# Token cross-attention with residual, top-8 slot routing, GRU, slot attention

A Trainium2 kernel in raw Bass, and a series of changes to it. Each change is traced through the code, then its result is given.

The kernel handles 8 batches of 512 tokens as 32 tiles of 128 tokens, and its main loop runs 46 software-pipelined steps in which each engine works on tiles at different stages. In a step `pe` forms scores, context and transposes in eight PSUM banks, the vector engine does statistics, softmax pieces and top-8 routing, `act` does exponentials, tanh and gelu, and `pool` does residual sums and scale factors. Routed tokens are summed into 64 slots per batch, which pass through a GRU and slot attention before the output tiles are formed and stored. Buffers and banks are placed by hand and many are reused, and explicit semaphores with counted waits are all that orders the five instruction streams.

## The inputs

The reference program's inputs, by name, type and shape:

~~~text
x: float32 [8, 512, 512]
ctx_1024: float32 [8, 512, 512]
condB_pt: float32 [8]
_lenS2: int32 [8]
L0_xcond_W_a: float32 [512, 512]
L0_xcond_W_c: float32 [512, 1024]
L0_ffn_slot_init: float32 [64, 512]
L0_ffn_w1: float32 [1024, 256]
L0_ffn_b1: float32 [256]
L0_ffn_w2: float32 [256, 64]
L0_ffn_b2: float32 [64]
L0_ffn_tau: float32 [1]
L0_ffn_Wih: float32 [1536, 512]
L0_ffn_Whh: float32 [1536, 512]
L0_ffn_bih: float32 [1536]
L0_ffn_bhh: float32 [1536]
L0_ffn_wq: float32 [512, 128]
L0_ffn_bq: float32 [128]
L0_ffn_wk: float32 [512, 128]
L0_ffn_bk: float32 [128]
L0_ffn_wv: float32 [512, 512]
L0_ffn_bv: float32 [512]
L0_ffn_ln_g: float32 [512]
L0_ffn_ln_b: float32 [512]
L0_ffn_wvp: float32 [512, 512]
L0_ffn_bvp: float32 [512]
L0_ffn_wo: float32 [512, 512]
L0_ffn_bo: float32 [512]
~~~

## The kernel

This version passes the check below. Parts that the changes do not touch are left out, as marked.

~~~python
from contextlib import ExitStack
import concourse.bass as bass
from concourse import mybir
import numpy as np
F32, F32R, I32 = mybir.dt.float32, mybir.dt.float32r, mybir.dt.int32
ALU, ACT, AX = mybir.AluOpType, mybir.ActivationFunctionType, mybir.AxisListType
P = 128
NB, T, D = 8, 512, 512
KC = D // P
TPB = T // P
NT = NB * TPB
NPAIR = NB // 2
NS, TOPK = 64, 8
DQ, DH = D // 4, D // 2
HC = DH // P
GC = 3 * KC
REACH = 16.0
DEV = 128.0
WIN = 34
UNI, WS = WIN, WIN + 2
WG = 3
NG = -(-NB // WG)
WP = WG * WS
MASKED = 1.0e30
EPS = 1e-5
VECS = (("b1", HC), ("bih", GC), ("bhh", GC), ("bq", 1), ("bk", 1), ("ln_g", KC), ("ln_b", KC), ("bvp", KC))
SLOTS = NB * NS
HALF = D // 2
XW = HALF + 2
HT = T // 2
W1_STEP = [[TPB * (b + 1) + n for n in range(2 * HC)] for b in range(NB)]
GELU_STEP = [TPB * b + 7 for b in range(NB)]
LOGIT_STEP = [TPB * b + 8 for b in range(NB - 1)] + [TPB * NB + 5]
TOPK_STEP = [TPB * b + 9 for b in range(NB - 1)] + [TPB * NB + 5]
SLOT_STEP = [TPB * b + 12 for b in range(NB)]
STEPS = SLOT_STEP[-1] + TPB + 1
BIAS_STEP, GATES_STEP, GATES_A = KC, KC, 4
EB = NB - 2
EP, EN, LN = EB // 2, EB * NS, (NB - EB) * NS
EARLY_AT = [TPB * NB + 4 + (2 * i) // 3 for i in range(GC)]
RZ_AT = [EARLY_AT[3 * c + 1] for c in range(KC)]
N_AT = [EARLY_AT[3 * c + 2] + 1 for c in range(KC)]
NEW_AT = [n + 1 for n in N_AT]
STEPS = max(STEPS, NEW_AT[-1] + 1)
def wait(eng, sem, value):
    if value > 0:
        eng.wait_ge(sem, value)
def live(t, lo=0, hi=NT):
    return lo <= t < hi
def program(nc, d):
# ... lines 51 to 53 left out
    cursor = {}
    def region(name, start):
        cursor[name] = start
    def place(name, shape, dt, where):
        size = int(np.prod(shape[1:])) * 4
        at = cursor[where]
        cursor[where] = -(-(at + size) // 32) * 32
        return nc.alloc_sbuf_tensor_at(name, shape, dt, offset=at)
    region("x", base)
    X = place("X", [P, NT, 2, XW], F32, "x")
# ... lines 64 to 103 left out
    persist_start = cursor["a2"]
    def at_of(name):
        return nc_at[name]
    nc_at = {"xhT": a2_start, "xh": early_end - 2 * D * 4, "h1T": early_end, "w1": early_end + HC * T * 4,
# ... lines 108 to 118 left out
    V = place("V", [P, NPAIR, D], F32, "b2")
# ... lines 120 to 147 left out
    SV = place("SV", [P, NPAIR, D], F32, "c4")
# ... lines 149 to 164 left out
    def small(name, cols, dt=F32, rows=P):
        return place(name, [rows, cols], dt, "keep")
# ... lines 167 to 187 left out
    def early(name, cols, dt=F32, rows=P):
        return place(name, [rows, cols], dt, "early2")
# ... lines 190 to 206 left out
    EW_hi = place("EW_hi", [WP, NG, D], F32R, "ew")
    EW_lo = place("EW_lo", [WP, NG, D], F32R, "ew")
    encf = place("encf", [P, TPB, P], F32, "ew")
    region("ew", cursor["ew"])
    ridx = place("ridx", [1, NB * WS], F32, "ew")
    assert cursor["ew"] <= persist_start + NPAIR * TPB * P * 4 + KC * SLOTS * 4
    region("c2", at_of("xhT"))
    OST = 8
    ost = place("ost", [P, OST, D], F32, "c2")
    region("c7", at_of("xT") + 2 * SLOTS * 4)
    stage = place("stage", [P, 2, TPB, P], F32, "c7")
    BANK = 512
    psum = ctx.enter_context(nc.psum_tensor("psum", [P, 8 * BANK], F32))
    banks = [psum[:, i * BANK:(i + 1) * BANK] for i in range(8)]
    trS, trX, OA, OB, H0, H1, LG, SI = banks
    HB = (H0, H1)
    CB = (OA, H0, H1, SI)
    RING = (OA, OB, trX)
    LATE, YB, VB = (H0, H1, SI), (H1, SI), (OB, LG)
    SC = BANK - HALF - WS
    OUT = psum[:, 3 * BANK - HALF:3 * BANK + HALF]
    ATC = TPB * NS
    def tile_x(t):
        return X[:, t, :, 0:HALF]
    def halves(a):
        return a.rearrange("p (h n) -> p h n", h=2)
    def dev_of(t):
        return X[:, t, 0, HALF + 1:HALF + 2]
    sems = {}
    def S(name):
        if name not in sems:
            sems[name] = ctx.enter_context(nc.semaphore("s_" + name))
        return sems[name]
    def bc(ap, n, axis):
        shape = list(ap.shape)
        return ap.unsqueeze(axis).broadcast_to(shape[:axis] + [n] + shape[axis:])
    def late(buf):
        return buf[:, 0, :].rearrange("p (c b s) -> p c b s", c=KC, s=NS)
    def mm3(pe, out, w_hi, w_lo, m_hi, m_lo, start, stop):
        pe.matmul(out, w_hi, m_hi, start=start, stop=False)
        pe.matmul(out, w_lo, m_hi, start=False, stop=False)
        return pe.matmul(out, w_hi, m_lo, start=False, stop=stop)
# ... lines 249 to 251 left out
    def chunks(name, lo=0, n=KC):
        return d[name][lo * P:(lo + n) * P, :].rearrange("(c p) n -> p c n", p=P)
    block = ctx.enter_context(nc.Block())
    @block.sync
    def _(sp):
        def x_load(t):
            sp.dma_start(tile_x(t), x_v[:, t, :, :]).then_inc(S(f"x_in{t % 4}"), 16)
        def xT_load(t):
            sp.dma_start(xT[:, t % 4, :, :], xT_v[:, :, t * P:(t + 1) * P]).then_inc(S(f"xT_in{t % 4}"), 16)
        for dst, src in ((win[:, :], d["win"]), (winrow[:, :], d["winrow"]), (leni[:, :], d["len"])):
            sp.dma_start(dst, src).then_inc(S("in_win"), 16)
# ... lines 263 to 266 left out
        sp.dma_start(Wc1T[:, :, :], chunks("WcT")).then_inc(S("in_wc1"), 16)
        sp.dma_start(Wc2_raw[:, :, :], chunks("WcT", KC)).then_inc(S("in_wc2"), 16)
        for t in range(1, 4):
            x_load(t)
            xT_load(t)
        sp.dma_start(w1_raw[:, :, :], chunks("w1")).then_inc(S("in_w1"), 16)
        sp.dma_start(w1b[:, :, :], chunks("w1", KC)).then_inc(S("in_w1"), 16)
        sp.dma_start(WvpT[:, :, :], chunks("WvpT")).then_inc(S("in_wo"), 16)
        sp.dma_start(Wo[:, :, :], chunks("wo")).then_inc(S("in_wo"), 16)
# ... lines 276 to 311 left out
        for t in range(NT):
            sp.wait_ge(S("o"), t + 1)
            sp.dma_start(o_v[:, t, :], ost[:, t % OST, :]).then_inc(S(f"out{t % OST}"), 16)
        for i in range(OST):
            sp.wait_ge(S(f"out{i}"), 16 * (NT // OST))
    @block.gpsimd
    def _(pool):
        done = [0]
        def link(ins):
            done[0] += 1
            ins.then_inc(S("scale"), 1)
            pool.wait_ge(S("scale"), done[0])
        pool.memset(ident[:, :], 0.0).then_inc(S("zero"), 1)
        pool.memset(first[:, :].bitcast(F32), 0.0).then_inc(S("zero"), 1)
        pool.memset(half[:, :], 1.0).then_inc(S("zero"), 1)
        pool.memset(ones[:, :], 1.0).then_inc(S("const"), 1)
        pool.memset(neghalf[:, :], -0.5).then_inc(S("const"), 1)
        pool.memset(madd_r[:, :].bitcast(F32), 0.0).then_inc(S("const"), 1)
        pool.memset(cmean[:, :], -1.0 / D).then_inc(S("const"), 1)
        pool.wait_ge(S("zero"), 3)
        pool.affine_select(out=ident[:, :], in_=ident[:, :], compare_op=ALU.not_equal, fill=1.0, base=0,
                           pattern=[[-1, P]], channel_multiplier=1).then_inc(S("ident"), 1)
        pool.memset(first[0:1, :].bitcast(F32), 1.0).then_inc(S("const"), 1)
        pool.affine_select(out=half[:, 0:1], in_=half[:, 0:1], compare_op=ALU.is_gt, fill=0.0, base=NS,
# ... lines 336 to 342 left out
        def keys(b):
            at = slice(b * WS, (b + 1) * WS)
            pool.tensor_copy(GW_hi[:, :, 0:WS], G_hi[:, :, at]).then_inc(S("keys"), 1)
            pool.tensor_copy(GW_lo[:, :, 0:WS], G_lo[:, :, at]).then_inc(S("keys"), 1)
        def scales1(t, n=2):
            pool.wait_ge(S("ag1"), t + n)
            c = slice(t % 4, t % 4 + n)
            wait(pool, S("sd1"), t // 2)
            link(pool.tensor_scalar(ve1[:, 0:n], mr1[:, c, 1], EPS, None, ALU.add))
            link(pool.tensor_tensor(rr1[:, c], ve1[:, 0:n], neghalf[:, 0:n], ALU.pow))
            pool.tensor_tensor(sd1[:, c], ve1[:, 0:n], rr1[:, c], ALU.mult).then_inc(S("sd1"), 1)
        def low_x(t):
            pool.wait_ge(S("hh"), t + 1)
            pool.tensor_tensor(hT_lo[:, t % 2, :, :], xT[:, t % 4, :, :], hT_hi[:, t % 2, :, :].bitcast(F32),
                               ALU.subtract).then_inc(S("hl"), 1)
        def residual(r):
            pool.wait_ge(S("th"), r + 1)
            pool.tensor_tensor(tile_x(r), tile_x(r), halves(th[:, :]), ALU.add).then_inc(S("x2"), 1)
        def scales2(r):
# ... lines 362 to 368 left out
            link(pool.tensor_tensor(mr2[:, 1:2], ve2[:, :], r2all[:, r:r + 1], ALU.mult))
            pool.tensor_copy(X[:, r, :, HALF:XW], bc(mr2[:, :], 2, 1)).then_inc(S("ms2"), 1)
        def step(s):
            r = s - 1
            if live(r):
                residual(r)
            if live(s + 1):
                low_x(s + 1)
            if live(r):
                scales2(r)
            if s % 2 == 0 and live(s + 2):
                scales1(s + 2)
            if s % TPB == TPB - 1 and live(s // TPB + 1, 0, NB):
                pool.wait_ge(S("sc"), s + 1)
                keys(s // TPB + 1)
# ... lines 384 to 389 left out
        for c in range(KC):
            pool.wait_ge(S("gn"), c + 1)
            wait(pool, S("snt"), c - 1)
            pool.tensor_tensor(gd[:, c % 2, 0:EN].rearrange("p (b s) -> p b s", s=NS), bc(slotT[:, c, :], EB, 1),
                               gn[:, c % 2, 0:EN].rearrange("p (b s) -> p b s", s=NS), ALU.subtract).then_inc(S("gd"), 1)
        pool.wait_ge(S("gn"), 2 * KC)
        pool.wait_ge(S("snt"), KC)
        for b in range(NB - EB):
            pool.tensor_tensor(late(gd)[:, :, b, :], slotT[:, :, :], late(gn)[:, :, b, :], ALU.subtract).then_inc(S("gd"), 1)
# ... lines 399 to 408 left out
    def _(v):
        count = {}
        def link(ins, name):
            count[name] = count.get(name, 0) + 1
            ins.then_inc(S(name), 1)
            v.wait_ge(S(name), count[name])
        def stats1(t):
            v.wait_ge(S(f"x_in{t % 4}"), 16 * (t // 4 + 1))
            wait(v, S("ag1"), t)
            link(v.bn_stats(st1[:, :], tile_x(t)), "stat")
            wait(v, S("sd1"), (t - 4) // 2 + 1)
            v.bn_aggr(mr1[:, t % 4, :], st1[:, :]).then_inc(S("ag1"), 1)
# ... lines 421 to 455 left out
        for c in range(KC):
            v.wait_ge(S("encT"), c + 1)
            v.tensor_copy(encWT[:, c, :], banks[c][:, 0:NG * WP]).then_inc(S("encWT"), 1)
        v.wait_ge(S("encWT"), KC)
        v.wait_ge(S("gall"), 1)
        with v.If(f > 0):
            v.sem_inc(S("u_out"), 1)
            with v.Fori(0, NB * KC) as i:
                v.wait_ge(S("u_mm"), i + 1)
                v.tensor_copy(encWT[:, bass.ds(i % KC, 1), bass.ds((i // KC) * WS + UNI, 1)],
                              bc(banks[7][:, 0:1], 1, 1)).then_inc(S("u_out"), 1)
                v.wait_ge(S("u_out"), i + 2)
        v.tensor_copy(flagf[:, :], anyv[:, 0:1]).then_inc(S("u_done"), 1)
# ... lines 469 to 475 left out
        link(v.tensor_reduce(slotmean[:, :], slotT[:, :, :], AX.X, ALU.add), "rt")
        v.tensor_scalar(slotmean[:, :], slotmean[:, :], 1.0 / NS, None, ALU.mult).then_inc(S("slotmean"), 1)
        link(v.tensor_tensor(brz[:, 0:2 * KC], bih[:, 0:2 * KC], bhh[:, 0:2 * KC], ALU.add), "rt")
        link(v.tensor_copy(brz[:, 2 * KC:], bhh[:, 2 * KC:]), "rt")
# ... lines 480 to 497 left out
        v.wait_ge(S("hb_mm"), 1)
        v.tensor_tensor(hb[:, :], trX[:, 0:HC], b1, ALU.add).then_inc(S("hb"), 1)
        v.wait_ge(S("in_w1"), 32)
        link(v.tensor_copy(w1_hi[:, :, :], w1_raw[:, :, :]), "w1s")
        link(v.tensor_tensor(w1_lo[:, :, :], w1_raw[:, :, :], w1_hi[:, :, :].bitcast(F32), ALU.subtract), "w1s")
        g3 = lambda a: a.rearrange("p (j s) -> p j s", s=NS)
        b3 = lambda a: a.rearrange("p (b s) -> p b s", s=NS)
        def early_slots(s):
            if s in RZ_AT:
                c = RZ_AT.index(s)
                w = c % 2
                wait(v, S("snt"), c - 1)
                for gate, (dst, name) in enumerate(((gr, "gr_in"), (gz, "gz_in"))):
                    v.wait_ge(S("gi"), 3 * c + gate + 1)
                    v.tensor_tensor(b3(dst[:, w, 0:EN]), b3(RING[gate][:, 0:EN]),
                                    bc(ghT[:, gate * KC + c, :], EB, 1), ALU.add).then_inc(S(name), 1)
            if s in N_AT:
                c = N_AT.index(s)
                w = c % 2
                v.wait_ge(S("gr"), c + 1)
                link(v.scalar_tensor_tensor(b3(gn[:, w, 0:EN]), b3(gr[:, w, 0:EN]), 1.0, bc(ghT[:, 2 * KC + c, :], EB, 1),
                                            ALU.add, ALU.mult), "zl")
                v.wait_ge(S("gi"), 3 * c + 3)
                v.tensor_tensor(gn[:, w, 0:EN], RING[2][:, 0:EN], gn[:, w, 0:EN], ALU.add).then_inc(S("gn_in"), 1)
            if s in NEW_AT:
                c = NEW_AT.index(s)
                w = c % 2
                v.wait_ge(S("gz"), c + 1)
                v.wait_ge(S("gd"), c + 1)
                link(v.scalar_tensor_tensor(gz[:, w, 0:EN], gz[:, w, 0:EN], 1.0, gd[:, w, 0:EN], ALU.add, ALU.mult), "zl")
                v.scalar_tensor_tensor(SnT[:, c, 0:EN], gz[:, w, 0:EN], 0.5, gn[:, w, 0:EN], ALU.mult, ALU.add).then_inc(S("snt"), 1)
        def extras(s):
            if s == BIAS_STEP + 1:
                v.wait_ge(S("bp_mm"), 1)
                v.tensor_tensor(bpr, H1[32:33, :], bpr, ALU.add).then_inc(S("bp"), 1)
            if s == GATES_STEP + GATES_A:
                v.wait_ge(S("gh_mm"), GATES_A)
                v.tensor_tensor(ghT[:, 0:8, :], g3(SI[:, :]), bc(brz[:, 0:8], NS, 2), ALU.add).then_inc(S("gh"), 1)
            if s == GATES_STEP + GATES_A + 1:
                v.wait_ge(S("gh_mm"), GATES_A + 1)
                link(v.tensor_tensor(ghT[:, 8:12, :], g3(SI[:, 0:256]), bc(brz[:, 8:12], NS, 2), ALU.add), "rt")
                v.tensor_scalar(ghT[:, 8:12, :], ghT[:, 8:12, :], 0.5, None, ALU.mult).then_inc(S("gh"), 1)
        def low_xh(r):
            v.wait_ge(S("xhh"), r + 1)
            dst = slice(r % TPB * P, r % TPB * P + P)
            v.tensor_tensor(xhT_lo[:, :, dst], trX[:, :].rearrange("p (c n) -> p c n", c=KC),
                            xhT_hi[:, :, dst].bitcast(F32), ALU.subtract).then_inc(S("xl"), 1)
        def scores_max(s):
            v.wait_ge(S("sc"), s + 1)
            link(v.tensor_reduce(negmax[:, :], OA[:, SC:SC + WS], AX.X, ALU.max, negate=True), "soft")
            v.wait_ge(S("sd1"), s // 2 + 1)
            v.tensor_tensor(nmr[:, :], negmax[:, :], rr1[:, s % 4:s % 4 + 1], ALU.mult).then_inc(S("nmr"), 1)
        def stats2(r):
            v.wait_ge(S("x2"), r + 1)
            link(v.bn_stats(st2[:, :], tile_x(r)), "stat")
            wait(v, S("ms2"), r)
            v.bn_aggr(mr2[:, :], st2[:, :]).then_inc(S("ag2"), 1)
        def weights_of(s):
            v.wait_ge(S("ex"), s + 1)
            link(v.reciprocal(erec[:, :], esum[:, :]), "soft")
            link(v.tensor_scalar(ev[:, :], e[:, :], erec[:, :], sd1[:, s % 4:s % 4 + 1], ALU.mult, ALU.mult), "soft")
            wait(v, S("at"), s)
            st = stack[:, :].rearrange("p (a n) -> p a n", a=3)
            link(v.tensor_copy(st[:, 0:3:2, :].bitcast(F32R), bc(ev[:, :], 2, 1)), "soft")
            v.tensor_tensor(st[:, 1, :], ev[:, :], st[:, 0, :], ALU.subtract).then_inc(S("al"), 1)
        def logits_out(b):
            v.wait_ge(S("lg"), b + 1)
            v.tensor_tensor(lgs[:, :, :], g3(LG[:, 0:TPB * NS]), bc(b2s[:, :], TPB, 1), ALU.add).then_inc(S("lgs"), 1)
        def topk(b, part):
            if part == 0:
                v.wait_ge(S("lgs"), b + 1)
                for q in range(TPB):
                    v.max(m8[:, q, :], lgs[:, q, :]).then_inc(S("m8"), 1)
            if part == 1:
                v.wait_ge(S("m8"), TPB * (b + 1))
                v.tensor_tensor(lsub[:, :, :], lgs[:, :, :], bc(m8[:, :, 0], NS, 2), ALU.subtract).then_inc(S("ls"), 1)
                for q in range(TPB):
                    v.match_replace(kept[:, q, :], m8[:, q, :], lgs[:, q, :], -3.0e38).then_inc(S("mr"), 1)
            if part == 2:
                par = b % 2
                v.wait_ge(S("ek"), b + 1)
                v.wait_ge(S("mr"), TPB * (b + 1))
                link(v.scalar_tensor_tensor(kept[:, :, :], kept[:, :, :], -2.9e38, lsub[:, :, :], ALU.is_lt, ALU.mult), "top")
                link(v.tensor_reduce(ksum[:, :], kept[:, :, :], AX.X, ALU.add), "top")
                link(v.reciprocal(krec[:, :], ksum[:, :]), "top")
                v.wait_ge(S("rs2"), TPB * (b + 1))
                link(v.tensor_tensor(kr[:, :], krec[:, :], r2all[:, TPB * b:TPB * (b + 1)], ALU.mult), "top")
                wait(v, S("si"), TPB * (b - 2))
                if b // 2 >= 2:
                    v.wait_ge(S("tt"), b // 2 - 1)
                v.tensor_tensor(A2[:, b // 2 % 2, :, par * NS:(par + 1) * NS], kept[:, :, :], bc(kr[:, :], NS, 2),
                                ALU.mult).then_inc(S("a2"), 1)
        def slot_inputs(b):
            v.wait_ge(S("si"), TPB * (b + 1))
            link(v.tensor_scalar(den[:, :], SI[:, HALF + 1:XW], 1e-8, None, ALU.add), "top")
            link(v.reciprocal(rden[:, :], den[:, :]), "top")
            wait(v, S("st"), b)
            v.tensor_scalar(sin[:, :], SI[:, 0:HALF], SI[:, HALF:HALF + 1], rden[:, :],
                            ALU.subtract, ALU.mult).then_inc(S("sin"), 1)
        def step(s):
            extras(s)
            if live(s + 3):
                stats1(s + 3)
            if live(s - 2):
                low_xh(s - 2)
            if s in TOPK_STEP:
                logits_out(TOPK_STEP.index(s))
            if live(s):
                scores_max(s)
            if live(s - 1):
                stats2(s - 1)
            if live(s):
                weights_of(s)
            early_slots(s)
            for b in range(NB):
                for part in range(3):
                    if TOPK_STEP[b] + part == s:
                        topk(b, part)
                if SLOT_STEP[b] + TPB - 1 == s:
                    slot_inputs(b)
        for s in range(STEPS):
            step(s)
        l4 = lambda a: a.rearrange("p (c b s) -> p c b s", c=KC, s=NS)
        for gate, (dst, name) in enumerate(((gr, "gr_in"), (gz, "gz_in"))):
            v.wait_ge(S("gi_late"), gate + 1)
            v.wait_ge(S("snt"), KC)
            for b in range(NB - EB):
                v.tensor_tensor(late(dst)[:, :, b, :], l4(LATE[gate])[:, :, b, :], ghT[:, gate * KC:(gate + 1) * KC, :],
                                ALU.add).then_inc(S(name), 1)
        v.wait_ge(S("gr"), KC + 1)
# ... lines 628 to 633 left out
        def scores(lo, hi, n):
            v.wait_ge(S("ss"), n)
            link(v.scalar_tensor_tensor(sc[:, lo:hi, :], s3(banks[2])[:, lo:hi, :], float(DQ) ** -0.5,
                                        bc(blockmask[:, :], hi - lo, 1), ALU.mult, ALU.add), "soft")
            v.tensor_reduce(nmax4[:, lo:hi], sc[:, lo:hi, :], AX.X, ALU.max, negate=True).then_inc(S("smx"), 1)
        def weights(lo, hi, n):
            v.wait_ge(S("sex"), hi)
            link(v.reciprocal(arec4[:, lo:hi], asum4[:, lo:hi]), "soft")
            v.tensor_tensor(at[:, lo:hi, :], at[:, lo:hi, :], bc(arec4[:, lo:hi], P, 2), ALU.mult).then_inc(S("satt"), 1)
        def weights_turned(lo, hi, n):
            v.wait_ge(S("satT"), n)
            v.tensor_copy(atT[:, lo:hi, :], s3(banks[4])[:, lo:hi, :]).then_inc(S("atT"), 1)
        def values(g):
            v.wait_ge(S("v"), g + 1)
            v.tensor_tensor(V[:, g, :], VB[g % 2], bvr[:, :], ALU.add).then_inc(S("vs"), 1)
# ... lines 649 to 657 left out
        def y_low(g):
            v.wait_ge(S("yhi"), g + 2)
            v.tensor_tensor(ynT_lo[:, g % 2, :, :], ynT[:, g % 2, :, :], ynT_hi[:, g % 2, :, :].bitcast(F32),
                            ALU.subtract).then_inc(S("ylo"), 1)
        def slot_values(g):
            v.wait_ge(S("sv_mm"), g + 1)
            v.wait_ge(S("bpb"), 1)
            v.tensor_tensor(SV[:, g, :], VB[g % 2], bpb[:, :], ALU.add).then_inc(S("sv"), 1)
            v.wait_ge(S("sv_hi"), g + 1)
            v.tensor_tensor(SV_lo[:, g, :], SV[:, g, :], SV_hi[:, g, :].bitcast(F32), ALU.subtract).then_inc(S("sv_lo"), 1)
# ... lines 668 to 671 left out
        v.scalar_tensor_tensor(SnT[:, :, EN:], gz[:, 0, :].rearrange("p (c n) -> p c n", c=KC), 0.5,
                               gn[:, 0, :].rearrange("p (c n) -> p c n", c=KC), ALU.mult, ALU.add).then_inc(S("snt"), 1)
        scores(0, EP, 1)
        values(0)
# ... lines 676 to 694 left out
        def out_tiles(g):
            for i in range(2 * TPB):
                t = 2 * TPB * g + i
                v.wait_ge(S("oc"), t + 1)
                wait(v, S(f"out{t % OST}"), 16 * (t // OST))
                v.scalar_tensor_tensor(halves(ost[:, t % OST, :]), halves(CB[i % 4]), dev_of(t), tile_x(t),
                                       ALU.mult, ALU.add).then_inc(S("o"), 1)
# ... lines 702 to 708 left out
    def _(act):
        done = [0]
        def link(ins):
            done[0] += 1
            ins.then_inc(S("act_prep"), 1)
            act.wait_ge(S("act_prep"), done[0])
# ... lines 715 to 726 left out
        for c in range(KC):
            act.activation(WaT[:, c, :], WaT[:, c, :], ACT.Identity, bias=wneg[:, c:c + 1]).then_inc(S("wa"), 1)
        def high_x(t):
            act.wait_ge(S(f"xT_in{t % 4}"), 16 * (t // 4 + 1))
            wait(act, S("gwd"), t - 1)
            act.copy(hT_hi[:, t % 2, :, :], xT[:, t % 4, :, :]).then_inc(S("hh"), 1)
        def early_slots(s):
            if s in RZ_AT:
                c = RZ_AT.index(s)
                for buf, name in ((gr, "gr"), (gz, "gz")):
                    act.wait_ge(S(name + "_in"), c + 1)
                    act.activation(buf[:, c % 2, 0:EN], buf[:, c % 2, 0:EN], ACT.Tanh, scale=0.5).then_inc(S(name), 1)
            if s in N_AT:
                c = N_AT.index(s)
                act.wait_ge(S("gn_in"), c + 1)
                act.activation(gn[:, c % 2, 0:EN], gn[:, c % 2, 0:EN], ACT.Tanh,
                               bias=bih[:, 2 * KC + c:2 * KC + c + 1]).then_inc(S("gn"), 1)
        def high_xh(r):
            act.wait_ge(S("t2"), r + 1)
            b, h = r // TPB, r % TPB // 2
            wait(act, S("w1"), 4 * (b - 1) + 2 * h + 2 if b else 0)
            dst = slice(r % TPB * P, r % TPB * P + P)
            act.copy(xhT_hi[:, :, dst], trX[:, :].rearrange("p (c n) -> p c n", c=KC)).then_inc(S("xhh"), 1)
        def exp_of(s):
            act.wait_ge(S("nmr"), s + 1)
            wait(act, S("al"), s)
            act.activation(e[:, :], OA[:, SC:SC + WS], ACT.Exp, bias=nmr[:, :], scale=rr1[:, s % 4:s % 4 + 1],
                           accum_out=esum[:, :]).then_inc(S("ex"), 1)
        def turned_weights(s):
            act.wait_ge(S("at"), s + 1)
            wait(act, S("cx"), s)
            act.copy(aTs[0:WP, :], LG[0:WP, ATC:ATC + P]).then_inc(S("as"), 1)
        def norm2(r):
            act.wait_ge(S("nm2"), r + 1)
            wait(act, S("t2"), r)
            act.activation(halves(xh[:, :]), tile_x(r), ACT.Identity, bias=nm2[:, :], scale=r2all[:, r:r + 1]).then_inc(S("xn"), 1)
        def tanh_of(s):
            act.wait_ge(S("cx"), s + 1)
            wait(act, S("x2"), s)
            act.activation(th[:, :], OUT[:, :], ACT.Tanh, scale=rr1[:, s % 4:s % 4 + 1]).then_inc(S("th"), 1)
        def gelu(b):
            for h in range(2):
                act.wait_ge(S("w1"), 4 * b + 2 * h + 2)
                wait(act, S("lg"), b)
                for o in range(HC):
                    act.activation(h1T[:, o, h * HT:(h + 1) * HT], HB[h][:, o * HT:(o + 1) * HT], ACT.Gelu,
                                   bias=hb[:, o:o + 1]).then_inc(S("ge"), 1)
        def step(s):
            if live(s - 2):
                high_xh(s - 2)
            if live(s + 1):
                high_x(s + 1)
            if live(s):
                exp_of(s)
            for b in range(NB):
                if TOPK_STEP[b] + 1 == s:
                    act.wait_ge(S("ls"), b + 1)
                    act.activation(lsub[:, :, :], lsub[:, :, :], ACT.Exp).then_inc(S("ek"), 1)
                if SLOT_STEP[b] + TPB == s:
                    act.wait_ge(S("st"), b + 1)
                    act.copy(siT[:, :, b * NS:(b + 1) * NS].rearrange("p (h k) s -> p k h s", h=2),
                             trS[:, 0:HALF].rearrange("p (k h s) -> p k h s", k=2, h=2)).then_inc(S("siv"), 1)
                if b % 2 and SLOT_STEP[b] + 1 == s:
                    act.wait_ge(S("tt"), b // 2 + 1)
                    act.copy(alT[:, b // 2 * TPB:(b // 2 + 1) * TPB, :], trS.rearrange("p (q n) -> p q n", q=TPB)).then_inc(S("te"), 1)
            if live(s):
                turned_weights(s)
                tanh_of(s)
            if live(s - 1):
                norm2(s - 1)
            early_slots(s)
            if live(s, 0, KC):
                act.wait_ge(S("wp_mm"), s + 1)
                act.copy(Wp[:, s, :], HB[s % 2]).then_inc(S("wp"), 1)
            if s in GELU_STEP:
                gelu(GELU_STEP.index(s))
        high_x(0)
        for s in range(STEPS):
            step(s)
        def query_key(lo, hi, n):
            for i, (dst, bias) in enumerate(((qT, bq), (kT, bk))):
                act.wait_ge(S("qk"), n + i + 1)
                act.activation(dst[:, lo:hi], banks[i][:, lo:hi], ACT.Identity, bias=bias[:, :]).then_inc(S("qkT"), 1)
        def exps(lo, hi, n):
            act.wait_ge(S("smx"), n)
            for g in range(lo, hi):
                act.activation(at[:, g, :], sc[:, g, :], ACT.Exp, bias=nmax4[:, g:g + 1],
                               accum_out=asum4[:, g:g + 1]).then_inc(S("sex"), 1)
# ... lines 815 to 822 left out
        act.wait_ge(S("bp_all"), 1)
        act.copy(bpb[:, :], VB[1]).then_inc(S("bpb"), 1)
        act.wait_ge(S("snt"), KC + 1)
        act.copy(Wp_hi[:, :, :], Wp[:, :, :]).then_inc(S("yhi"), 1)
        exps(0, EP, 1)
        query_key(EN, SLOTS, 2)
        act.wait_ge(S("in_misc"), 16 * 6)
        def turned_y(g):
# ... lines 831 to 835 left out
            act.wait_ge(S("ynT"), KC * (g + 1))
            act.copy(ynT_hi[:, g % 2, :, :], ynT[:, g % 2, :, :]).then_inc(S("yhi"), 1)
        def slot_values(g):
            act.wait_ge(S("sv"), g + 1)
            act.copy(SV_hi[:, g, :], SV[:, g, :]).then_inc(S("sv_hi"), 1)
        def alpha_tiles(g, par):
            b = 2 * g + par
# ... lines 843 to 845 left out
            act.wait_ge(S("stage"), b + 1)
            act.copy(al_hi[:, par, :, :], stage[:, par, :, :]).then_inc(S("al_hi"), 1)
        exps(EP, NPAIR, 2)
        act.wait_ge(S("half"), 2)
# ... lines 850 to 865 left out
    def _(pe):
        pe.wait_ge(S("flag"), 1)
        f = pe.value_load(flag[0:1, 0:1], min_val=0, max_val=NB)
        pe.wait_ge(S("ident"), 1)
        pe.wait_ge(S("const"), 5)
        pe.wait_ge(S("encw"), 16 * NG)
# ... lines 872 to 888 left out
        pe.wait_ge(S("encWT"), KC)
        pe.wait_ge(S("wa"), KC)
        for c in range(KC):
            for k in range(KC):
                last = pe.matmul(banks[4 + c][:, 0:NB * WS], WaT[:, k, c * P:(c + 1) * P], encWT[:, k, 0:NB * WS],
                                 start=k == 0, stop=k == KC - 1)
            last.then_inc(S("g_mm"), 1)
        pe.wait_ge(S("in_wc2"), 16)
        for k in range(KC):
            last = pe.matmul(trS[:, :], cmean[:, :], Wc2_raw[:, k, :], start=k == 0, stop=k == KC - 1)
        last.then_inc(S("wm_mm"), 1)
        pe.wait_ge(S("in_wc1"), 16)
        for g in range(NG):
            pe.wait_ge(S("g_lo"), g + 1)
            for k in range(KC):
                last = pe.matmul(banks[4 + g][0:WP, :], encWT[:, k, g * WP:(g + 1) * WP], Wc1T[:, k, :],
                                 start=k == 0, stop=k == KC - 1)
            last.then_inc(S("ew_mm"), 1)
        pe.wait_ge(S("in_w1"), 32)
        pe.wait_ge(S("slotmean"), 1)
        for o in range(HC):
            for k in range(KC):
                last = pe.matmul(trX[:, o:o + 1], w1b[:, k, o * P:(o + 1) * P], slotmean[:, k:k + 1],
                                 start=k == 0, stop=k == KC - 1)
        last.then_inc(S("hb_mm"), 1)
        def extras(s, late):
            if s < KC:
                if s == 0 and not late:
                    pe.wait_ge(S("in_wo"), 32)
                    pe.wait_ge(S("ew"), 2 * NG)
                wait(pe, S("wp"), s - 1)
                half_k = KC // 2
                for k in range(half_k * late, half_k * (late + 1)):
                    last = pe.matmul(HB[s % 2], WvpT[:, k, s * P:(s + 1) * P], Wo[:, k, :], start=k == 0, stop=k == KC - 1)
                if late:
                    last.then_inc(S("wp_mm"), 1)
            if s == BIAS_STEP and late:
                pe.wait_ge(S("wp"), KC)
                for k in range(KC):
                    last = pe.matmul(H1[32:33, :], bvp[:, k:k + 1], Wo[:, k, :], start=k == 0, stop=k == KC - 1)
                last.then_inc(S("bp_mm"), 1)
            if GATES_STEP <= s <= GATES_STEP + GATES_A and late:
                i = s - GATES_STEP
                if i == 0:
                    pe.wait_ge(S("in_whh"), 16)
                n = 2 * KC // GATES_A if i < GATES_A else KC
                if i == GATES_A:
                    pe.wait_ge(S("gh"), 1)
                for g in range(n):
                    j = (i * n if i < GATES_A else 2 * KC) + g
                    at = j * NS % BANK
                    for k in range(KC):
                        last = pe.matmul(SI[:, at:at + NS], WhhT[:, k, j * P:(j + 1) * P], slotT[:, k, :],
                                         start=k == 0, stop=k == KC - 1)
                last.then_inc(S("gh_mm"), 1)
        def early_gates(s):
            for i in range(GC):
                if EARLY_AT[i] == s:
                    c, gate = i // 3, i % 3
                    pe.wait_ge(S(f"in_wih{c}"), 16)
                    if i == 0:
                        pe.wait_ge(S("siv"), EB)
                        pe.wait_ge(S("th"), NT)
                        pe.wait_ge(S("xl"), NT)
# ... lines 953 to 958 left out
        def first_layer(s, part):
            for b in range(NB):
                if s in W1_STEP[b]:
                    n = W1_STEP[b].index(s)
                    h, o = n // HC, n % HC
                    if not part:
                        pe.wait_ge(S("w1s"), 2)
                        pe.wait_ge(S("xl"), TPB * b + 2 * h + 2)
                        if b == 0:
                            pe.wait_ge(S("wp"), KC)
                            pe.wait_ge(S("hb"), 1)
                            if h:
                                pe.wait_ge(S("bp"), 1)
                        wait(pe, S("ge"), 4 * (b - 1) + 2 * h + 2 if b else 0)
                    for c in range(2 * part, 2 * part + 2):
                        last = mm3(pe, HB[h][:, o * HT:(o + 1) * HT], w1_hi[:, c, o * P:(o + 1) * P], w1_lo[:, c, o * P:(o + 1) * P],
                                   xhT_hi[:, c, h * HT:(h + 1) * HT], xhT_lo[:, c, h * HT:(h + 1) * HT],
                                   c == 0, c == KC - 1)
                    if part:
                        last.then_inc(S("w1"), 1)
        def logits(b):
            pe.wait_ge(S("ge"), 4 * (b + 1))
            wait(pe, S("lgs"), b)
            for q in range(TPB):
                for o in range(HC):
                    last = pe.matmul(LG[:, q * NS:(q + 1) * NS], h1T[:, o, q * P:(q + 1) * P], w2s[:, o, :],
                                     start=o == 0, stop=o == HC - 1)
            last.then_inc(S("lg"), 1)
        def slot_sums(b, q):
            if q == 0:
                pe.wait_ge(S("a2"), b + 1)
                pe.wait_ge(S("gh"), 2)
                wait(pe, S("sin"), b)
            pe.wait_ge(S("ms2"), TPB * b + q + 1)
            al = A2[:, b // 2 % 2, q, b % 2 * NS:(b % 2 + 1) * NS]
            for h in range(2):
                last = pe.matmul(SI[h * NS:(h + 1) * NS, 0:XW], al, X[:, TPB * b + q, h, :], start=q == 0, stop=q == TPB - 1)
            last.then_inc(S("si"), 1)
        def turn_alpha(b, q):
            if b % 2 and q == 1:
                pe.wait_ge(S("siv"), b)
                for i in range(TPB):
                    last = pe.transpose(trS[:, i * P:(i + 1) * P], A2[:, b // 2 % 2, i, :], ident[:, :])
                last.then_inc(S("tt"), 1)
        def turn_slots(b):
            pe.wait_ge(S("sin"), b + 1)
            wait(pe, S("siv"), b)
            wait(pe, S("te"), (b + 1) // 2)
            for k in range(2):
                last = pe.transpose(trS[:, k * P:(k + 1) * P], sin[:, k * P:(k + 1) * P], ident[:, :])
            last.then_inc(S("st"), 1)
        def score(s):
            hi, lo = hT_hi[:, s % 2, :, :], hT_lo[:, s % 2, :, :]
            pe.wait_ge(S("hl"), s + 1)
            wait(pe, S("th"), s)
            if s % TPB == 0:
                pe.wait_ge(S("keys"), 2 * (s // TPB) + 2)
# ... lines 1016 to 1025 left out
        def step(s):
            if live(s):
                score(s)
            for b in range(NB):
                if SLOT_STEP[b] + TPB == s:
                    turn_slots(b)
                if live(s - SLOT_STEP[b], 0, TPB):
                    turn_alpha(b, s - SLOT_STEP[b])
            extras(s, 0)
            first_layer(s, 0)
            if live(s):
                pe.wait_ge(S("al"), s + 1)
                if s in TOPK_STEP:
                    pe.wait_ge(S("lgs"), TOPK_STEP.index(s) + 1)
                wait(pe, S("as"), s)
                pe.transpose(LG[0:WP, ATC:ATC + P], stack[:, :], ident[:, :]).then_inc(S("at"), 1)
            first_layer(s, 1)
            if live(s):
                pe.wait_ge(S("as"), s + 1)
                if s % TPB == 0 and s // TPB < WG:
                    pe.wait_ge(S(f"ew3_{s // TPB}"), 16 * 3)
                for n, out in enumerate((OA[:, BANK - HALF:], OB[:, 0:HALF])):
                    last = pe.matmul(out, aTs[0:WP, :], EW3[0:WP, s // TPB, n * HALF:(n + 1) * HALF], start=False,
                                     stop=True, skip_group_check=True)
                last.then_inc(S("cx"), 1)
            for b in range(NB):
                if live(s - SLOT_STEP[b], 0, TPB):
                    slot_sums(b, s - SLOT_STEP[b])
                if LOGIT_STEP[b] == s:
                    logits(b)
            extras(s, 1)
            early_gates(s)
            if live(s - 1):
                pe.wait_ge(S("xn"), s)
                wait(pe, S("xl"), s - 1)
                for c in range(KC):
                    last = pe.transpose(trX[:, c * P:(c + 1) * P], xh[:, c * P:(c + 1) * P], ident[:, :])
                last.then_inc(S("t2"), 1)
# ... lines 1064 to 1067 left out
        def query_key(lo, hi):
            for n, W in enumerate((Wq, Wk)):
                for k in range(KC):
                    last = pe.matmul(banks[n][:, lo:hi], W[:, k, :], SnT[:, k, lo:hi], start=k == 0, stop=k == KC - 1)
                last.then_inc(S("qk"), 1)
        def scores(lo, hi):
            for g in range(lo, hi):
                at_g = slice(g * P, (g + 1) * P)
                last = pe.matmul(banks[2][:, at_g], qT[:, at_g], kT[:, at_g], start=True, stop=True)
            last.then_inc(S("ss"), 1)
        def values(g):
            if g > 1:
                pe.wait_ge(S("vs"), g - 1)
            for k in range(KC):
                last = pe.matmul(VB[g % 2], SnT[:, k, g * P:(g + 1) * P], Wv[:, k, :], start=k == 0, stop=k == KC - 1)
            last.then_inc(S("v"), 1)
        def weights_turned(lo, hi, n):
            pe.wait_ge(S("satt"), n)
            for g in range(lo, hi):
                last = pe.transpose(banks[4][:, g * P:(g + 1) * P], at[:, g, :], ident[:, :])
            last.then_inc(S("satT"), 1)
# ... lines 1089 to 1105 left out
            last.then_inc(S("ytr"), 1)
        def values_of(g):
            pe.wait_ge(S("ylo"), g + 2)
            if g > 1:
                pe.wait_ge(S("sv"), g - 1)
            for c in range(KC):
                last = mm3(pe, VB[g % 2], ynT_hi[:, g % 2, c, :], ynT_lo[:, g % 2, c, :], Wp_hi[:, c, :], Wp_lo[:, c, :],
                           c == 0, c == KC - 1)
            last.then_inc(S("sv_mm"), 1)
        pe.wait_ge(S("te"), NPAIR)
        pe.wait_ge(S("bp"), 1)
        pe.matmul(VB[1], ones[32:33, :], bpr, start=True, stop=True).then_inc(S("bp_all"), 1)
        pe.wait_ge(S("siv"), NB)
        for gate in range(3):
            for c in range(KC):
                for k in range(KC):
                    last = pe.matmul(LATE[gate][:, c * LN:(c + 1) * LN], WihT[:, k, (3 * c + gate) * P:(3 * c + gate + 1) * P],
                                     siT[:, k, EN:], start=k == 0, stop=k == KC - 1)
            last.then_inc(S("gi_late"), 1)
        pe.wait_ge(S("snt"), KC)
        pe.wait_ge(S("in_qk"), 32)
        query_key(0, EN)
# ... lines 1128 to 1134 left out
        weights_turned(0, EP, 1)
        pe.wait_ge(S("snt"), KC + 1)
        query_key(EN, SLOTS)
        y_of(0)
# ... lines 1139 to 1145 left out
        y_turned(1)
        pe.wait_ge(S("vs"), NPAIR)
        values_of(0)
        y_of(3)
# ... lines 1150 to 1168 left out
def kernel(x, ctx_1024, condB_pt, _lenS2, L0_xcond_W_a, L0_xcond_W_c, L0_ffn_slot_init, L0_ffn_w1, L0_ffn_b1,
# ... lines 1170 to 1176 left out
    def columns(a):
        return _np.asarray(a).reshape(-1, P).T
    def row(a):
        return _np.asarray(a).reshape(1, -1)
    def turned(a):
        return _np.asarray(a).T
# ... lines 1183 to 1204 left out
    for name, a in data.items():
        a = _np.ascontiguousarray(a)
        arrays["in_" + name] = a
        d[name] = nc.dram_tensor("in_" + name, a.shape, _mybir.dt.from_np(a.dtype), kind="ExternalInput").ap()
    d["out"] = nc.dram_tensor("out_0", (NB * T, D), _mybir.dt.float32, kind="ExternalOutput").ap()
# ... lines 1210 to 1213 left out
~~~

## The check

Each version is built for the chip and then run in the instruction-level simulator with its race detector on. The run must end, and the outputs must be finite and agree with the reference within bounds. A version can fail by a data race (a PSUM bank conflict among them), a semaphore race, a deadlock, NaN or inf, wrong values, a read of memory that it has not written, or a refusal by the build. The simulator fills memory that was never written with NaN and refuses most reads of bytes that still belong to an earlier tile.

## Change 1, to the kernel above

~~~diff
--- before.py
+++ after.py
@@ -595,19 +595,16 @@
             v.tensor_scalar(sin[:, :], SI[:, 0:HALF], SI[:, HALF:HALF + 1], rden[:, :],
                             ALU.subtract, ALU.mult).then_inc(S("sin"), 1)
         def step(s):
-            extras(s)
-            if live(s + 3):
-                stats1(s + 3)
-            if live(s - 2):
-                low_xh(s - 2)
+            if live(s - 3):
+                low_xh(s - 3)
             if s in TOPK_STEP:
                 logits_out(TOPK_STEP.index(s))
             if live(s):
                 scores_max(s)
-            if live(s - 1):
-                stats2(s - 1)
-            if live(s):
                 weights_of(s)
+            if live(s + 3):
+                stats1(s + 3)
+            extras(s)
             early_slots(s)
             for b in range(NB):
                 for part in range(3):
@@ -615,6 +612,8 @@
                         topk(b, part)
                 if SLOT_STEP[b] + TPB - 1 == s:
                     slot_inputs(b)
+            if live(s - 1):
+                stats2(s - 1)
         for s in range(STEPS):
             step(s)
         l4 = lambda a: a.rearrange("p (c b s) -> p c b s", c=KC, s=NS)
~~~

The vector `step` is reordered: `low_xh` trails one step further, `stats1` and `extras` follow `weights_of`, and `stats2` ends the step. Two things are to be checked: whether each `xl` count that `pe` awaits before rewriting `trX` or running `first_layer` can arrive without a circular wait, and whether `stats2` at the step's end raises `ag2` without depending on work that itself needs `xn` or `ms2`.

`pe` ends step s with `wait(pe, S("xl"), s - 1)` ahead of the transposes into `trX`. That count comes from `low_xh(s - 2)`, which now opens vector step s + 1 and waits for `xhh` from `high_xh(s - 2)` in `act` step s, itself behind `t2` of `pe` step s - 1. `first_layer(s, 0)` at o = 0 has s = 4b + 4 + 2h and asks for `xl` 4b + 2h + 2 = s - 2, raised by `low_xh(s - 3)`, the first call of vector step s. `early_gates` asks for 32 in step 36, raised in vector step 34. Vector step s needs `pe` step s only through `score(s)`, `slot_sums`, `logits` and `early_gates`, all ahead of the closing `xl` wait, so no circle forms.

`stats2(s - 1)` waits for `x2` s and `ms2` s - 1. `residual(s - 1)` gives the first behind `th` s, which rests on `cx` of `pe` step s - 1. `scales2(s - 2)` gives the second one `pool` step earlier. `slot_inputs`, now ahead of it, needs `si`, which `pe` raises behind `ms2` s - 11, the count of a much earlier tile, and before it waits for `xn` s. So `ag2` reaches s.

Verdict: it passes the check.

Result: the version passed the check.

## Change 2, to the kernel above

~~~diff
--- before.py
+++ after.py
@@ -213,7 +213,7 @@
     region("c2", at_of("xhT"))
     OST = 8
     ost = place("ost", [P, OST, D], F32, "c2")
-    region("c7", at_of("xT") + 2 * SLOTS * 4)
+    region("c7", at_of("xhT") + OST * D * 4)
     stage = place("stage", [P, 2, TPB, P], F32, "c7")
     BANK = 512
     psum = ctx.enter_context(nc.psum_tensor("psum", [P, 8 * BANK], F32))
@@ -225,7 +225,7 @@
     LATE, YB, VB = (H0, H1, SI), (H1, SI), (OB, LG)
     SC = BANK - HALF - WS
     OUT = psum[:, 3 * BANK - HALF:3 * BANK + HALF]
-    ATC = TPB * NS
+    ALC, ATC = TPB * NS, TPB * NS + P
     def tile_x(t):
         return X[:, t, :, 0:HALF]
     def halves(a):
@@ -506,7 +506,6 @@
             if s in RZ_AT:
                 c = RZ_AT.index(s)
                 w = c % 2
-                wait(v, S("snt"), c - 1)
                 for gate, (dst, name) in enumerate(((gr, "gr_in"), (gz, "gz_in"))):
                     v.wait_ge(S("gi"), 3 * c + gate + 1)
                     v.tensor_tensor(b3(dst[:, w, 0:EN]), b3(RING[gate][:, 0:EN]),
@@ -560,11 +559,10 @@
             st = stack[:, :].rearrange("p (a n) -> p a n", a=3)
             link(v.tensor_copy(st[:, 0:3:2, :].bitcast(F32R), bc(ev[:, :], 2, 1)), "soft")
             v.tensor_tensor(st[:, 1, :], ev[:, :], st[:, 0, :], ALU.subtract).then_inc(S("al"), 1)
-        def logits_out(b):
-            v.wait_ge(S("lg"), b + 1)
-            v.tensor_tensor(lgs[:, :, :], g3(LG[:, 0:TPB * NS]), bc(b2s[:, :], TPB, 1), ALU.add).then_inc(S("lgs"), 1)
         def topk(b, part):
             if part == 0:
+                v.wait_ge(S("lg"), b + 1)
+                v.tensor_tensor(lgs[:, :, :], g3(LG[:, 0:TPB * NS]), bc(b2s[:, :], TPB, 1), ALU.add).then_inc(S("lgs"), 1)
                 v.wait_ge(S("lgs"), b + 1)
                 for q in range(TPB):
                     v.max(m8[:, q, :], lgs[:, q, :]).then_inc(S("m8"), 1)
@@ -584,7 +582,7 @@
                 link(v.tensor_tensor(kr[:, :], krec[:, :], r2all[:, TPB * b:TPB * (b + 1)], ALU.mult), "top")
                 wait(v, S("si"), TPB * (b - 2))
                 if b // 2 >= 2:
-                    v.wait_ge(S("tt"), b // 2 - 1)
+                    v.wait_ge(S("tt"), TPB * (b // 2 - 1))
                 v.tensor_tensor(A2[:, b // 2 % 2, :, par * NS:(par + 1) * NS], kept[:, :, :], bc(kr[:, :], NS, 2),
                                 ALU.mult).then_inc(S("a2"), 1)
         def slot_inputs(b):
@@ -600,8 +598,6 @@
                 stats1(s + 3)
             if live(s - 2):
                 low_xh(s - 2)
-            if s in TOPK_STEP:
-                logits_out(TOPK_STEP.index(s))
             if live(s):
                 scores_max(s)
             if live(s - 1):
@@ -766,9 +762,9 @@
             act.activation(th[:, :], OUT[:, :], ACT.Tanh, scale=rr1[:, s % 4:s % 4 + 1]).then_inc(S("th"), 1)
         def gelu(b):
             for h in range(2):
-                act.wait_ge(S("w1"), 4 * b + 2 * h + 2)
-                wait(act, S("lg"), b)
                 for o in range(HC):
+                    act.wait_ge(S("w1"), 4 * b + 2 * h + o + 1)
+                    wait(act, S("lg"), b)
                     act.activation(h1T[:, o, h * HT:(h + 1) * HT], HB[h][:, o * HT:(o + 1) * HT], ACT.Gelu,
                                    bias=hb[:, o:o + 1]).then_inc(S("ge"), 1)
         def step(s):
@@ -786,9 +782,10 @@
                     act.wait_ge(S("st"), b + 1)
                     act.copy(siT[:, :, b * NS:(b + 1) * NS].rearrange("p (h k) s -> p k h s", h=2),
                              trS[:, 0:HALF].rearrange("p (k h s) -> p k h s", k=2, h=2)).then_inc(S("siv"), 1)
-                if b % 2 and SLOT_STEP[b] + 1 == s:
-                    act.wait_ge(S("tt"), b // 2 + 1)
-                    act.copy(alT[:, b // 2 * TPB:(b // 2 + 1) * TPB, :], trS.rearrange("p (q n) -> p q n", q=TPB)).then_inc(S("te"), 1)
+                if b % 2 and SLOT_STEP[b] <= s < SLOT_STEP[b] + TPB:
+                    i = b // 2 * TPB + s - SLOT_STEP[b]
+                    act.wait_ge(S("tt"), i + 1)
+                    act.copy(alT[:, i, :], LG[:, ALC:ALC + P]).then_inc(S("te"), 1)
             if live(s):
                 turned_weights(s)
                 tanh_of(s)
@@ -969,7 +966,7 @@
                             pe.wait_ge(S("hb"), 1)
                             if h:
                                 pe.wait_ge(S("bp"), 1)
-                        wait(pe, S("ge"), 4 * (b - 1) + 2 * h + 2 if b else 0)
+                        wait(pe, S("ge"), 4 * (b - 1) + n + 1 if b else 0)
                     for c in range(2 * part, 2 * part + 2):
                         last = mm3(pe, HB[h][:, o * HT:(o + 1) * HT], w1_hi[:, c, o * P:(o + 1) * P], w1_lo[:, c, o * P:(o + 1) * P],
                                    xhT_hi[:, c, h * HT:(h + 1) * HT], xhT_lo[:, c, h * HT:(h + 1) * HT],
@@ -995,15 +992,14 @@
                 last = pe.matmul(SI[h * NS:(h + 1) * NS, 0:XW], al, X[:, TPB * b + q, h, :], start=q == 0, stop=q == TPB - 1)
             last.then_inc(S("si"), 1)
         def turn_alpha(b, q):
-            if b % 2 and q == 1:
-                pe.wait_ge(S("siv"), b)
-                for i in range(TPB):
-                    last = pe.transpose(trS[:, i * P:(i + 1) * P], A2[:, b // 2 % 2, i, :], ident[:, :])
-                last.then_inc(S("tt"), 1)
+            if b % 2:
+                i = b // 2 * TPB + q
+                pe.wait_ge(S("a2"), b + 1)
+                wait(pe, S("te"), i)
+                pe.transpose(LG[:, ALC:ALC + P], A2[:, b // 2 % 2, q, :], ident[:, :]).then_inc(S("tt"), 1)
         def turn_slots(b):
             pe.wait_ge(S("sin"), b + 1)
             wait(pe, S("siv"), b)
-            wait(pe, S("te"), (b + 1) // 2)
             for k in range(2):
                 last = pe.transpose(trS[:, k * P:(k + 1) * P], sin[:, k * P:(k + 1) * P], ident[:, :])
             last.then_inc(S("st"), 1)
@@ -1035,8 +1031,6 @@
             first_layer(s, 0)
             if live(s):
                 pe.wait_ge(S("al"), s + 1)
-                if s in TOPK_STEP:
-                    pe.wait_ge(S("lgs"), TOPK_STEP.index(s) + 1)
                 wait(pe, S("as"), s)
                 pe.transpose(LG[0:WP, ATC:ATC + P], stack[:, :], ident[:, :]).then_inc(S("at"), 1)
             first_layer(s, 1)
@@ -1112,7 +1106,7 @@
                 last = mm3(pe, VB[g % 2], ynT_hi[:, g % 2, c, :], ynT_lo[:, g % 2, c, :], Wp_hi[:, c, :], Wp_lo[:, c, :],
                            c == 0, c == KC - 1)
             last.then_inc(S("sv_mm"), 1)
-        pe.wait_ge(S("te"), NPAIR)
+        pe.wait_ge(S("te"), NPAIR * TPB)
         pe.wait_ge(S("bp"), 1)
         pe.matmul(VB[1], ones[32:33, :], bpr, start=True, stop=True).then_inc(S("bp_all"), 1)
         pe.wait_ge(S("siv"), NB)
~~~

The change moves `stage`, turns `A2` tile by tile through `LG`, counts `gelu` handshakes per chunk, and drops some `lgs` and `snt` waits. Two things are to be checked: whether `pe` writes to `LG` and `HB[h]` stay ordered against the vector and `act` reads of those banks, and whether `early_slots` rewrites `gr` and `gz` only after their last readers without `snt`.

`H0` is one bank of 512 columns, and `HT` = 256 puts both chunks of h = 0 in it, on all 128 partitions. In `act` step 7 `gelu(0)` reads columns 0:256 and raises `ge` to 1, then reads columns 256:512 and raises it to 2. In `pe` step 8 `first_layer(8, 0)` has b = 1 and n = 0, so `wait(pe, S("ge"), 4 * (b - 1) + n + 1 if b else 0)` asks for 1. Its `xl` wait of 6 reaches back to `high_xh(5)`, which `act` issues ahead of `gelu(0)`. So `pe` may write `H0` while `act` still reads its other half. The Trainium skill's page "PSUM — Partial Sum Buffer" states that two engines on one bank and quadrant collide even at disjoint columns. This is a data race.

`LG` has a like fault in step 9: `topk(0, 0)` reads it behind `weights_of(9)`, whose `al` already releases the transpose into `LG`.

For c = 3, `gz[:, 1, 0:EN]` is rewritten in step 42, and the step-41 read that raises `snt` is no longer awaited. Both come after step 8.

Verdict: it fails with a data race.

Result: the version failed with a data race.

~~~text
PsumBankConflict: PSUM bank conflict (core 0): PE WRITE(psum) and the earlier Activation READ(psum) both use PSUM bank 4, partitions 0-31, and nothing orders them: the earlier instruction is Activation instruction #70 and engine PE is only synchronized with Activation instructions through #69. Two engines may not access one 2048-byte PSUM bank within the same 32-partition quadrant at the same time, reads included and whether or not their bytes overlap (here partitions 0-127 on Activation and 0-127 on PE): the bank is one single-ported RAM per partition and the hardware does not arbitrate. On trn2 the NEFF runs to completion and NRT reports TRAINIUM_NC_ERROR_TYPE_PSUM_COLLISION (NRT_EXEC_COMPLETED_WITH_ERR, code 1004), a colliding read can return corrupted data and a colliding Activation or DVE write is mostly dropped; measured for every pairing of a PE write, an Activation read or write and a DVE read or write in one block, clean across quadrants and across banks. Order the two with a semaphore wait, or put them on different banks. (neuron-cc's scheduler fences such pairs, in a pass concourse does not run; Tile serializes the accesses to each PSUM bank.)
[cut]
~~~

## Change 3, to the kernel above

~~~diff
--- before.py
+++ after.py
@@ -772,28 +772,29 @@
                     act.activation(h1T[:, o, h * HT:(h + 1) * HT], HB[h][:, o * HT:(o + 1) * HT], ACT.Gelu,
                                    bias=hb[:, o:o + 1]).then_inc(S("ge"), 1)
         def step(s):
-            if live(s - 2):
-                high_xh(s - 2)
-            if live(s + 1):
-                high_x(s + 1)
+            if live(s - 3):
+                high_xh(s - 3)
+            if live(s - 1):
+                turned_weights(s - 1)
             if live(s):
                 exp_of(s)
+            if live(s - 2):
+                norm2(s - 2)
+            if live(s - 1):
+                tanh_of(s - 1)
+            if live(s + 2):
+                high_x(s + 2)
             for b in range(NB):
+                if SLOT_STEP[b] + TPB == s:
+                    act.wait_ge(S("st"), b + 1)
+                    act.copy(siT[:, :, b * NS:(b + 1) * NS].rearrange("p (h k) s -> p k h s", h=2),
+                             trX[:, 0:HALF].rearrange("p (k h s) -> p k h s", k=2, h=2)).then_inc(S("siv"), 1)
+                if b % 2 and SLOT_STEP[b] + 1 == s:
+                    act.wait_ge(S("tt"), b // 2 + 1)
+                    act.copy(alT[:, b // 2 * TPB:(b // 2 + 1) * TPB, :], trX.rearrange("p (q n) -> p q n", q=TPB)).then_inc(S("te"), 1)
                 if TOPK_STEP[b] + 1 == s:
                     act.wait_ge(S("ls"), b + 1)
                     act.activation(lsub[:, :, :], lsub[:, :, :], ACT.Exp).then_inc(S("ek"), 1)
-                if SLOT_STEP[b] + TPB == s:
-                    act.wait_ge(S("st"), b + 1)
-                    act.copy(siT[:, :, b * NS:(b + 1) * NS].rearrange("p (h k) s -> p k h s", h=2),
-                             trS[:, 0:HALF].rearrange("p (k h s) -> p k h s", k=2, h=2)).then_inc(S("siv"), 1)
-                if b % 2 and SLOT_STEP[b] + 1 == s:
-                    act.wait_ge(S("tt"), b // 2 + 1)
-                    act.copy(alT[:, b // 2 * TPB:(b // 2 + 1) * TPB, :], trS.rearrange("p (q n) -> p q n", q=TPB)).then_inc(S("te"), 1)
-            if live(s):
-                turned_weights(s)
-                tanh_of(s)
-            if live(s - 1):
-                norm2(s - 1)
             early_slots(s)
             if live(s, 0, KC):
                 act.wait_ge(S("wp_mm"), s + 1)
@@ -801,6 +802,7 @@
             if s in GELU_STEP:
                 gelu(GELU_STEP.index(s))
         high_x(0)
+        high_x(1)
         for s in range(STEPS):
             step(s)
         def query_key(lo, hi, n):
~~~

The change reorders the `act` `step`, delays several stages by one step, loads `high_x` further ahead, and copies `siT` and `alT` from `trX`. Two things are to be checked: whether `tanh_of(s - 1)`, placed behind `exp_of(s)`, can raise `th` to the count that `score(s)` awaits, and whether `trX` holds what `turn_slots` and `turn_alpha` produced when `st` and `tt` are raised.

`score(s)` waits for `th` s. `tanh_of(s - 1)`, which raises it, stands in `act` step s behind `exp_of(s)`, whose `nmr` s + 1 comes from `scores_max(s)` after `sc` s + 1, the count of `score(s)` itself. From s = 1 that is a circle, though step 0 has to be passed first.

`turn_slots` and `turn_alpha` still transpose into `trS`, while the copies to `siT` and `alT` now read `trX`. `st` and `tt` therefore announce another bank. That would spoil the slots from step 16 on.

In `act` step 0 the guards `live(s - 1)`, `live(s - 2)` and `live(s - 3)` are false, so `turned_weights(0)` is put off to step 1. Step 0 still ends with `act.wait_ge(S("wp_mm"), s + 1)`, which asks for 1. `pe` raises `wp_mm` in `extras(0, 1)`, behind `pe.wait_ge(S("as"), s + 1)`, which also asks for 1. `as` is 0 until `turned_weights(0)`, which `act` holds behind its `wp_mm` wait. Each engine waits for the other: a deadlock inside step 0.

Verdict: it deadlocks.

Result: the version deadlocked.

~~~text
DeadlockException: Deadlock detected!
simulate(): machine quiescent with 17 timeline(s) still parked — deadlock:
  core 0 I-1336: parked on SemWait { wait: SyncWait { sync_type: semaphore, id: 162, ant_name: Some("s_sc"), wait_mode: sem_ge_imm, wait_value: Some(2), wait_reg: None }, receive_overhead_ns: 7 }
  core 0 I-1338: parked on DeviceAcquire { device: Engine { engine: DVE, component: WAIT_STAGE }, role: OTHER, parts: DeviceParts { mask: 65535, mode: 0 } }
  core 0 I-268: parked on SemWait { wait: SyncWait { sync_type: semaphore, id: 124, ant_name: Some("s_hl"), wait_mode: sem_ge_imm, wait_value: Some(3), wait_reg: None }, receive_overhead_ns: 0 }
[cut]
~~~
